# A change to a kernel

A Trainium2 kernel in Tile. Each change is traced through the code before it is run; then its result is given, and at the end why.

## The inputs

From the reference program:

~~~python
kernel_name = 'mk_cond_resid_d2_seqx_r2_135c8f'
~~~

The reference program's inputs, by name, type and shape:

~~~text
x: float32 [64, 128, 2048]
itok_B_0_15: int32 [64]
itok_B_78_3631: int32 [64]
L0_cond_weights: float32 [16, 128, 128]
L1_cond_log_dt: float32 [128]
L1_cond_C: float32 [128, 64, 2]
L1_cond_log_A_real: float32 [128, 64]
L1_cond_A_imag: float32 [128, 64]
L1_cond_D: float32 [128]
~~~

## The kernel

This version passes the check below. Lines that stand in the diff are not repeated here, as marked.

~~~python
import math
from contextlib import ExitStack
import numpy as np
import concourse.bass as bass
import concourse.tile as tile
from concourse import mybir
from concourse._compat import with_exitstack
from concourse.masks import make_identity
F32 = mybir.dt.float32
I32 = mybir.dt.int32
AF = mybir.ActivationFunctionType
ALU = mybir.AluOpType
PSUM = bass.MemoryType.PSUM
DRAM = bass.MemoryType.DRAM
P = 128
MAGIC = 12582912.0
MAGIC12 = 3072.0
TWO_PI = 6.283185
INV_2PI = 1.0 / (2.0 * math.pi)
INV_2PI_HI = round(INV_2PI * 2**14) / 2**14
INV_2PI_LO = INV_2PI - INV_2PI_HI
# ... lines 22 to 206 stand in the diff
    tc: tile.TileContext,
    x: bass.AP,
    cond: bass.AP,
    length: bass.AP,
    weights: bass.AP,
    log_dt: bass.AP,
    c_in: bass.AP,
    log_a_real: bass.AP,
    a_imag: bass.AP,
    d_in: bass.AP,
# ... lines 217 to 237 stand in the diff
    s0 = ctx.enter_context(tc.tile_pool(name="s0", bufs=6))
    dram = ctx.enter_context(tc.tile_pool(name="dram", bufs=1, space=DRAM))
    psp = ctx.enter_context(tc.tile_pool(name="psp", bufs=1, space=PSUM))
    scr = [dram.tile([P, C, HL], F32, tag=f"scr{s}", name=f"scr{s}") for s in range(NS)]
    kpad = dram.tile([C, KP], F32, tag="kpad", name="kpad")
    carry = dram.tile([NP, P, 2, B], F32, tag="carry", name="carry")
    w1d = dram.tile([S * C, C], F32, tag="w1d", name="w1d")
    rowid = const.tile([P, B], I32, tag="rowid", name="rowid")
    ident = const.tile([P, P], F32, tag="ident", name="ident")
    ptab = const.tile([P, NPAR, NP], F32, tag="ptab", name="ptab")
# ... lines 248 to 258 stand in the diff
        nc.sync.dma_start(xbs[s, n], src.rearrange("b c t -> c b t"))
    def weigh(s, b):
        w1s[s, b] = s0.tile([P, C], F32, tag="w1", name=f"w1_{s}_{b}")
# ... lines 262 to 410 stand in the diff
    NI = NS * NG
    def seg(i):
        return divmod(i, NG)
    def load(i):
        s, g = seg(i)
        xs[i] = big.tile([P, CG, HL], F32, tag="x", name=f"x_{i}")
        nc.sync.dma_start(xs[i], scr[s][:, g * CG : (g + 1) * CG, :])
    def weights_of(i):
        s, g = seg(i)
        tts[i] = s1.tile([P, CG, Q], F32, tag="tt", name=f"tt_{i}")
        row = kpad[g * CG : (g + 1) * CG, :]
        nc.gpsimd.dma_start(tts[i], bass.AP(row.tensor, row.offset, [[1, P], [KP, CG], [1, Q]]))
        pb = psp.tile([P, GP, 2, P], F32, tag="tr", name=f"pb_{i}", bufs=2)
        for d in range(GP):
            pair = g * GP + d
            for part in range(2):
# ... lines 427 to 439 stand in the diff
        first = ss[i][:, :, :, 0, 0, :]
        if s == 0:
            nc.gpsimd.memset(first, 0.0)
        else:
# ... lines 444 to 450 stand in the diff
            for c in range(2):
# ... lines 452 to 458 stand in the diff
        def times(row, new, src, own, d):
            pair = g * GP + d
            factor = ptab[:, row, pair : pair + 1]
            nc.vector.scalar_tensor_tensor(new[:, d, 0:2], src, factor, own[:, d, 0:2], ALU.mult, ALU.add)
        for m in range(max(lo, 1 if s == 0 else 0), min(hi, NQ if s < NS - 1 else NQ - 1)):
            f, k = divmod(m, KK)
            old, own = st[:, :, :, k, f, :], st[:, :, :, k + 1, f, :]
            new = st[:, :, :, 0, 1, :] if m == KK - 1 else own
            for d in range(GP):
                times(LR, new, old[:, d, 0:2], own, d)
                if d == 0:
                    nc.vector.tensor_scalar(old[:, :, 2], old[:, :, 0], -1.0, None, ALU.mult)
            for d in range(GP):
                times(LI, new, old[:, d, 1:3], new, d)
    def carry_on(i):
        s, g = seg(i)
# ... lines 475 to 488 stand in the diff
        pair = g * GP + d
        st = ss[i]
        e = es[pair // TP]
        for k in range(KK):
            for part in range(2):
                for c in range(2):
                    nc.tensor.matmul(
                        ys[i, d][:, c, k, :],
                        st[half[c], d, part, k, :, :].rearrange("p f b -> p (f b)"),
                        e[half[c], pair % TP, part, 0:Q],
                        start=False,
                        stop=(part == 1),
                        skip_group_check=True,
# ... lines 502 to 508 stand in the diff
    def store(i):
        s, g = seg(i)
        for f in range(2):
            t0 = s * SL + f * HL
            nc.sync.dma_start(out[:, g * CG : (g + 1) * CG, t0 : t0 + HL], xs[i][half[f]])
        del xs[i]
# ... lines 515 to 524 stand in the diff
            project(s, b, q, psp.tile([P, BK], F32, tag="tr", name=f"p0_{s}_{b}_{q}", bufs=2))
            done += 1
    def prepare(n):
        nonlocal begun, told
        while begun < min(n + BT * QB, len(pieces)):
            fetch(pieces[begun][0], pieces[begun][1] // BT)
            begun += BT * QB
        while told < min(n, len(pieces)):
            weigh(*pieces[told][:2])
# ... lines 534 to 555 stand in the diff
            scan(i + 1, 0, 2 if seg(i + 1)[0] == 0 else 1)
        for d in range(GP):
            if i >= 0:
                outputs(i, d)
            if nxt and d == 0:
                scan(i + 1, 2, 3) if seg(i + 1)[0] == 0 else scan(i + 1, 1, 2)
        if nxt:
# ... lines 563 to 575 stand in the diff
    "itok_B_78_3631",
    "L0_cond_weights",
    "L1_cond_log_dt",
    "L1_cond_C",
    "L1_cond_log_A_real",
    "L1_cond_A_imag",
    "L1_cond_D",
]
def kernel(**inputs):
    import concourse.bacc as bacc
    from concourse.bass_utils import run_bass_kernel_spmd
    nc = bacc.Bacc("TRN2", target_bir_lowering=False, num_devices=1)
    arrays, args = {}, []
    for name in _INS:
        a = np.ascontiguousarray(inputs[name])
        arrays[f"in_{name}_dram"] = a
        args.append(nc.dram_tensor(f"in_{name}_dram", a.shape, mybir.dt.from_np(a.dtype), kind="ExternalInput").ap())
    shape = arrays["in_x_dram"].shape
    args.append(nc.dram_tensor("out_0_dram", shape, F32, kind="ExternalOutput").ap())
    with tile.TileContext(nc) as tc:
        cond_resid_ssm_kernel(tc, *args)
    r = run_bass_kernel_spmd(nc, [arrays], core_ids=[0])
    return r.results[0]["out_0_dram"]
~~~

## The check

Each version is built for the chip and then run in the instruction-level simulator with its race detector on. The run must end, and the outputs must be finite and agree with the reference within bounds. A version can fail by a data race, a semaphore race, a deadlock, NaN or inf, wrong values, a read of memory that it has not written, or a refusal by the build. The simulator fills memory that was never written with NaN and refuses most reads of bytes that still belong to an earlier tile. Tile gives a tile its slot at its first write; tiles of one tag take their slots in the order in which the code first writes them, while other ready work may be reordered; a deadlock over slots is found when the kernel is built.

## Change 1, to the kernel above

~~~diff
--- before.py
+++ after.py
@@ -22,185 +22,268 @@
 LN2_HI = round(math.log(2.0) * 2**14) / 2**14
 LN2_LO = math.log(2.0) - LN2_HI
 LOG2E = 1.0 / math.log(2.0)
-DRE, FHI, FLO, CR, CI, LR, LI = range(7)
-NPAR = 7
+DRE, FHI, FLO, PHI, AMP, NAMP, LR, LI = range(8)
+NPAR = 8
 Q = 128
-NS = 2
-GP = 2
+SEGS = (1024, 1024)
 TP = 4
-def _frac(nc, t, k):
-    nc.vector.tensor_scalar(k, t, MAGIC, MAGIC, ALU.add, ALU.subtract)
-    nc.vector.tensor_tensor(t, t, k, ALU.subtract)
-def _exp(nc, pool, out, x, n, name):
-    k = pool.tile([P, n], F32, tag=f"{name}_k", name=f"{name}_k")
-    ki = pool.tile([P, n], I32, tag=f"{name}_ki", name=f"{name}_ki")
-    nc.vector.tensor_scalar(x, x, -87.0, 88.0, ALU.max, ALU.min)
-    nc.vector.tensor_scalar(k, x, LOG2E, MAGIC, ALU.mult, ALU.add)
-    nc.vector.tensor_scalar(k, k, MAGIC, None, ALU.subtract)
-    nc.vector.scalar_tensor_tensor(x, k, -LN2_HI, x, ALU.mult, ALU.add)
-    nc.vector.scalar_tensor_tensor(x, k, -LN2_LO, x, ALU.mult, ALU.add)
-    nc.vector.tensor_scalar(out, x, 1.0 / math.factorial(8), 1.0 / math.factorial(7), ALU.mult, ALU.add)
-    for d in range(6, -1, -1):
-        nc.vector.tensor_tensor(out, out, x, ALU.mult)
-        nc.vector.tensor_scalar(out, out, 1.0 / math.factorial(d), None, ALU.add)
-    nc.vector.tensor_scalar(ki, k, 127.0, float(2**23), ALU.add, ALU.mult)
-    nc.vector.tensor_tensor(out, out, ki.bitcast(F32), ALU.mult)
-def _parameters(nc, pool, psp, ptab, wk, ident, log_dt, c_in, log_a_real, a_imag, meanwhile):
-    N = a_imag.shape[1]
-    V = nc.vector
-    def new(name, n=N):
-        return pool.tile([P, n], F32, tag=name, name=name)
-    logs = new("logs", N + 1)
-    nc.scalar.dma_start(logs[:, 0:1], log_dt.rearrange("(h o) -> h o", o=1))
-    nc.scalar.dma_start(logs[:, 1 : N + 1], log_a_real)
-    aim = new("aim")
-    nc.scalar.dma_start(aim, a_imag)
-    cc = pool.tile([P, N, 2], F32, tag="cc", name="cc")
-    nc.scalar.dma_start(cc, c_in)
-    exps = new("exps", N + 1)
-    _exp(nc, pool, exps, logs, N + 1, "xl")
-    dt = exps[:, 0:1]
-    are = new("are")
-    V.tensor_scalar(are, exps[:, 1 : N + 1], -1.0, None, ALU.mult)
-    dre = new("dre")
-    V.tensor_scalar(dre, are, dt, None, ALU.mult)
-    dim = new("dim")
-    V.tensor_scalar(dim, aim, dt, None, ALU.mult)
-    hi, lo, fhi, flo = new("hi"), new("lo"), new("fhi"), new("flo")
-    V.tensor_scalar(lo, dim, 4097.0, None, ALU.mult)
-    V.tensor_tensor(hi, lo, dim, ALU.subtract)
-    V.tensor_tensor(hi, lo, hi, ALU.subtract)
-    V.tensor_tensor(lo, dim, hi, ALU.subtract)
-    V.tensor_scalar(fhi, dim, INV_2PI, MAGIC12, ALU.mult, ALU.add)
-    V.tensor_scalar(fhi, fhi, MAGIC12, None, ALU.subtract)
-    V.scalar_tensor_tensor(flo, hi, INV_2PI_HI, fhi, ALU.mult, ALU.subtract)
-    V.scalar_tensor_tensor(flo, lo, INV_2PI_HI, flo, ALU.mult, ALU.add)
-    V.scalar_tensor_tensor(flo, dim, INV_2PI_LO, flo, ALU.mult, ALU.add)
-    turns = pool.tile([P, 2, 2, N], F32, tag="turns", name="turns")
-    tk = pool.tile([P, 2, 2, N], F32, tag="tk", name="tk")
-    for i, steps in enumerate((1.0, float(Q))):
-        t, k = turns[:, i, 0, :], tk[:, i, 0, :]
-        V.tensor_scalar(t, fhi, steps, None, ALU.mult)
-        _frac(nc, t, k)
-        V.scalar_tensor_tensor(t, flo, steps, t, ALU.mult, ALU.add)
-        _frac(nc, t, k)
-        V.tensor_scalar(turns[:, i, 1, :], t, 0.25, None, ALU.add)
-        _frac(nc, turns[:, i, 1, :], tk[:, i, 1, :])
-    trig = pool.tile([P, 2, 2, N], F32, tag="trig", name="trig")
-    half = new("half")
-    meanwhile()
-    nc.scalar.activation(trig, turns, AF.Sin, scale=TWO_PI)
-    nc.scalar.activation(half, turns[:, 0, 0, :], AF.Sin, scale=TWO_PI / 2)
-    x, em = new("x"), new("em")
-    V.tensor_scalar(x, dre, -32.0, 1.0 / 64, ALU.max, ALU.mult)
-    V.tensor_scalar(em, x, 1.0 / math.factorial(9), 1.0 / math.factorial(8), ALU.mult, ALU.add)
+ATAN = [
+    c / (4 * math.pi)
+    for c in (
+        0.9999993329,
+        -0.3332985605,
+        0.1994653599,
+        -0.1390853351,
+        0.0964200441,
+        -0.0559098861,
+        0.0218612288,
+        -0.0040540580,
+    )
+]
+def _weave(*chains):
+    chains = list(chains)
+    while chains:
+        for chain in list(chains):
+            if chain in chains and next(chain, chain) is chain:
+                chains = [c for c in chains if c is not chain]
+            yield
+def _exp(V, out, x, k, ki):
+    V.tensor_scalar(x, x, -87.0, 88.0, ALU.max, ALU.min)
+    yield
+    V.tensor_scalar(k, x, LOG2E, MAGIC, ALU.mult, ALU.add)
+    yield
+    V.tensor_scalar(k, k, MAGIC, None, ALU.subtract)
+    yield
+    V.scalar_tensor_tensor(x, k, -LN2_HI, x, ALU.mult, ALU.add)
+    yield
+    V.scalar_tensor_tensor(x, k, -LN2_LO, x, ALU.mult, ALU.add)
+    yield
+    V.tensor_scalar(out, x, 1.0 / math.factorial(8), None, ALU.mult)
+    yield
+    V.tensor_scalar(ki, k, 127.0, float(2**23), ALU.add, ALU.mult)
     for d in range(7, 0, -1):
-        V.tensor_tensor(em, em, x, ALU.mult)
-        V.tensor_scalar(em, em, 1.0 / math.factorial(d), None, ALU.add)
-    V.tensor_tensor(em, em, x, ALU.mult)
-    for _ in range(6):
-        V.scalar_tensor_tensor(em, em, 2.0, em, ALU.add, ALU.mult)
-    zr, zi, tmp = new("zr"), new("zi"), new("tmp")
-    V.tensor_tensor(zr, em, trig[:, 0, 1, :], ALU.mult)
-    V.tensor_tensor(half, half, half, ALU.mult)
-    V.scalar_tensor_tensor(zr, half, -2.0, zr, ALU.mult, ALU.add)
-    V.scalar_tensor_tensor(zi, em, 1.0, trig[:, 0, 0, :], ALU.add, ALU.mult)
-    cr, ci = cc[:, :, 0], cc[:, :, 1]
-    nr, ni = new("nr"), new("ni")
-    V.tensor_tensor(nr, cr, zr, ALU.mult)
-    V.tensor_tensor(tmp, ci, zi, ALU.mult)
-    V.tensor_tensor(nr, nr, tmp, ALU.subtract)
-    V.tensor_tensor(ni, cr, zi, ALU.mult)
-    V.tensor_tensor(tmp, ci, zr, ALU.mult)
-    V.tensor_tensor(ni, ni, tmp, ALU.add)
-    big, ar, ai, den = new("big"), new("ar"), new("ai"), new("den")
-    V.tensor_scalar(big, aim, -1.0, None, ALU.mult)
-    V.tensor_tensor(big, big, aim, ALU.max)
-    V.scalar_tensor_tensor(big, are, -1.0, big, ALU.mult, ALU.max)
-    V.reciprocal(big, big)
-    V.tensor_tensor(ar, are, big, ALU.mult)
-    V.tensor_tensor(ai, aim, big, ALU.mult)
-    V.tensor_tensor(den, ar, ar, ALU.mult)
-    V.tensor_tensor(tmp, ai, ai, ALU.mult)
-    V.tensor_tensor(den, den, tmp, ALU.add)
-    V.reciprocal(den, den)
-    V.tensor_tensor(den, den, big, ALU.mult)
-    gr, gi = new("gr"), new("gi")
-    V.tensor_tensor(gr, nr, ar, ALU.mult)
-    V.tensor_tensor(tmp, ni, ai, ALU.mult)
-    V.tensor_tensor(gr, gr, tmp, ALU.add)
-    V.tensor_tensor(gr, gr, den, ALU.mult)
-    V.tensor_tensor(gi, ni, ar, ALU.mult)
-    V.tensor_tensor(tmp, nr, ai, ALU.mult)
-    V.tensor_tensor(gi, gi, tmp, ALU.subtract)
-    V.tensor_tensor(gi, gi, den, ALU.mult)
-    x2, s, r, i2, p, q = new("x2"), new("s"), new("r"), new("i2"), new("p"), new("q")
-    def root(y, x):
-        nc.scalar.activation(y, x, AF.Sqrt)
-        V.tensor_scalar(y, y, 1e-20, None, ALU.max)
-        V.reciprocal(tmp, y)
-        V.tensor_tensor(tmp, tmp, x, ALU.mult)
-        V.tensor_tensor(y, y, tmp, ALU.add)
-        V.tensor_scalar(y, y, 0.5, None, ALU.mult)
-    V.scalar_tensor_tensor(s, gr, -1.0, gr, ALU.mult, ALU.max)
-    V.scalar_tensor_tensor(p, gi, -1.0, gi, ALU.mult, ALU.max)
-    V.tensor_tensor(s, s, p, ALU.max)
-    V.tensor_scalar(s, s, 1e-30, None, ALU.max)
-    V.reciprocal(x2, s)
-    V.tensor_tensor(r, gr, x2, ALU.mult)
-    V.tensor_tensor(i2, gi, x2, ALU.mult)
-    V.tensor_scalar(s, s, 2.0, None, ALU.mult)
-    V.tensor_tensor(p, r, r, ALU.mult)
-    V.tensor_tensor(q, i2, i2, ALU.mult)
-    V.tensor_tensor(p, p, q, ALU.add)
-    root(q, p)
-    V.scalar_tensor_tensor(p, r, -1.0, r, ALU.mult, ALU.max)
-    V.tensor_tensor(x2, q, p, ALU.add)
-    V.tensor_scalar(x2, x2, 0.5, None, ALU.mult)
-    root(p, x2)
-    V.reciprocal(q, p)
-    V.scalar_tensor_tensor(q, q, 0.5, i2, ALU.mult, ALU.mult)
-    root(x2, s)
-    V.tensor_tensor(p, p, x2, ALU.mult)
-    V.tensor_tensor(q, q, x2, ALU.mult)
-    c1r, c1i = new("c1r"), new("c1i")
-    V.tensor_scalar(r, r, 0.0, None, ALU.is_lt)
-    V.tensor_tensor(tmp, q, p, ALU.subtract)
-    V.tensor_tensor(tmp, tmp, r, ALU.mult)
-    V.tensor_tensor(c1r, p, tmp, ALU.add)
-    V.tensor_tensor(c1i, q, tmp, ALU.subtract)
-    mag = pool.tile([P, N], F32, tag="mag2", name="mag2")
-    arg = pool.tile([P, N], F32, tag="arg2", name="arg2")
-    V.tensor_scalar(arg, dre, float(Q), None, ALU.mult)
-    _exp(nc, pool, mag, arg, N, "xm")
-    lr, li = new("lr"), new("li")
-    V.tensor_tensor(lr, mag, trig[:, 1, 1, :], ALU.mult)
-    V.tensor_tensor(li, mag, trig[:, 1, 0, :], ALU.mult)
-    rows = pool.tile([P, NPAR, 2, N], F32, tag="rows", name="rows")
-    for row, src, scale in (
-        (DRE, dre, 1.0),
-        (FHI, fhi, 1.0),
-        (FLO, flo, 1.0),
-        (CR, c1r, 1.0),
-        (CI, c1i, 1.0),
-        (LR, lr, 1.0),
-        (LI, li, 1.0),
-    ):
+        V.scalar_tensor_tensor(out, out, 1.0 / math.factorial(d), x, ALU.add, ALU.mult)
+        yield
+    V.scalar_tensor_tensor(out, out, 1.0, ki.bitcast(F32), ALU.add, ALU.mult)
+    yield
+class _Parameters:
+    def __init__(self, nc, pool, psp, ptab, wk, ident, log_dt, c_in, log_a_real, a_imag):
+        self.nc, self.V, self.psp, self.ptab, self.wk, self.ident = nc, nc.vector, psp, ptab, wk, ident
+        N = self.N = a_imag.shape[1]
+        self.pool = pool
+        self.logs = self.new("logs", N + 1)
+        nc.scalar.dma_start(self.logs[:, 0:1], log_dt.rearrange("(h o) -> h o", o=1))
+        nc.scalar.dma_start(self.logs[:, 1 : N + 1], log_a_real)
+        self.aim = self.new("aim")
+        nc.scalar.dma_start(self.aim, a_imag)
+        self.cc = pool.tile([P, N, 2], F32, tag="cc", name="cc")
+        nc.scalar.dma_start(self.cc, c_in)
+        self.exps = self.new("exps", N + 1)
+        self.dre, self.dim = self.new("dre"), self.new("dim")
+        self.fhi, self.flo = self.new("fhi"), self.new("flo")
+        self.turns = pool.tile([P, 2, 2, N], F32, tag="turns", name="turns")
+        self.trig = pool.tile([P, 2, 2, N], F32, tag="trig", name="trig")
+        self.half = self.new("half")
+        self.em, self.mag, self.den = self.new("em"), self.new("mag"), self.new("den")
+        self.ar, self.ai = self.new("ar"), self.new("ai")
+        self.gr, self.gi = self.new("gr"), self.new("gi")
+        self.phi = pool.tile([P, 2, N], F32, tag="phi", name="phi")
+        self.turn1 = pool.tile([P, 2, N], F32, tag="turn1", name="turn1")
+    def new(self, name, n=None, dtype=F32):
+        return self.pool.tile([P, n or self.N], dtype, tag=name, name=name)
+    def rates(self):
+        N, V = self.N, self.V
+        yield from _exp(V, self.exps, self.logs, self.new("xl_k", N + 1), self.new("xl_ki", N + 1, I32))
+        dt = self.exps[:, 0:1]
+        V.tensor_scalar(self.dim, self.aim, dt, None, ALU.mult)
+        yield
+        V.tensor_scalar(self.dre, self.exps[:, 1 : N + 1], dt, -1.0, ALU.mult, ALU.mult)
+        yield
+    def frequencies(self):
+        V, dim, fhi, flo, turns = self.V, self.dim, self.fhi, self.flo, self.turns
+        hi, lo = self.new("hi"), self.new("lo")
+        tk = self.pool.tile([P, 2, self.N], F32, tag="tk", name="tk")
+        V.tensor_scalar(lo, dim, 4097.0, None, ALU.mult)
+        yield
+        V.tensor_scalar(fhi, dim, INV_2PI, MAGIC12, ALU.mult, ALU.add)
+        V.tensor_tensor(hi, lo, dim, ALU.subtract)
+        yield
+        V.tensor_scalar(fhi, fhi, MAGIC12, None, ALU.subtract)
+        V.tensor_tensor(hi, lo, hi, ALU.subtract)
+        yield
+        V.tensor_scalar(turns[:, 0, 0, :], fhi, 1.0, None, ALU.mult)
+        V.tensor_scalar(turns[:, 0, 1, :], fhi, float(Q), None, ALU.mult)
+        V.tensor_tensor(lo, dim, hi, ALU.subtract)
+        yield
+        V.scalar_tensor_tensor(flo, hi, INV_2PI_HI, fhi, ALU.mult, ALU.subtract)
+        V.tensor_scalar(tk, turns[:, 0], MAGIC, MAGIC, ALU.add, ALU.subtract)
+        yield
+        V.scalar_tensor_tensor(flo, lo, INV_2PI_HI, flo, ALU.mult, ALU.add)
+        V.tensor_tensor(turns[:, 0], turns[:, 0], tk, ALU.subtract)
+        yield
+        V.scalar_tensor_tensor(flo, dim, INV_2PI_LO, flo, ALU.mult, ALU.add)
+        yield
+        for i, steps in enumerate((1.0, float(Q))):
+            V.scalar_tensor_tensor(turns[:, 0, i, :], flo, steps, turns[:, 0, i, :], ALU.mult, ALU.add)
+        yield
+        V.tensor_scalar(tk, turns[:, 0], MAGIC, MAGIC, ALU.add, ALU.subtract)
+        yield
+        V.tensor_tensor(turns[:, 0], turns[:, 0], tk, ALU.subtract)
+        yield
+        V.tensor_scalar(turns[:, 1], turns[:, 0], 0.25, None, ALU.add)
+        yield
+        V.tensor_scalar(tk, turns[:, 1], MAGIC, MAGIC, ALU.add, ALU.subtract)
+        yield
+        V.tensor_tensor(turns[:, 1], turns[:, 1], tk, ALU.subtract)
+        yield
+    def sines(self):
+        self.nc.scalar.activation(self.trig, self.turns, AF.Sin, scale=TWO_PI)
+        self.nc.scalar.activation(self.half, self.turns[:, 0, 0, :], AF.Sin, scale=TWO_PI / 2)
+    def decays(self):
+        V, x, em = self.V, self.new("x"), self.em
+        V.tensor_scalar(x, self.dre, -32.0, 1.0 / 64, ALU.max, ALU.mult)
+        yield
+        V.tensor_scalar(em, x, 1.0 / math.factorial(9), None, ALU.mult)
+        yield
+        for d in range(8, 0, -1):
+            V.scalar_tensor_tensor(em, em, 1.0 / math.factorial(d), x, ALU.add, ALU.mult)
+            yield
+        for _ in range(6):
+            V.scalar_tensor_tensor(em, em, 2.0, em, ALU.add, ALU.mult)
+            yield
+    def inverse(self):
+        V, are, aim = self.V, self.exps[:, 1 : self.N + 1], self.aim
+        big, tmp, ar, ai, den = self.new("big"), self.new("tmp0"), self.ar, self.ai, self.den
+        V.scalar_tensor_tensor(big, aim, -1.0, aim, ALU.mult, ALU.max)
+        yield
+        V.tensor_tensor(big, big, are, ALU.max)
+        yield
+        V.reciprocal(big, big)
+        yield
+        V.scalar_tensor_tensor(ar, are, -1.0, big, ALU.mult, ALU.mult)
+        V.tensor_tensor(ai, aim, big, ALU.mult)
+        yield
+        V.tensor_tensor(den, ar, ar, ALU.mult)
+        V.tensor_tensor(tmp, ai, ai, ALU.mult)
+        yield
+        V.tensor_tensor(den, den, tmp, ALU.add)
+        yield
+        V.reciprocal(den, den)
+        yield
+        V.tensor_tensor(den, den, big, ALU.mult)
+        yield
+    def decay_of_chunk(self):
+        arg = self.new("arg")
+        self.V.tensor_scalar(arg, self.dre, float(Q), None, ALU.mult)
+        yield
+        yield from _exp(self.V, self.mag, arg, self.new("xm_k"), self.new("xm_ki", None, I32))
+    def gains(self):
+        V, trig, half, em = self.V, self.trig, self.half, self.em
+        zr, zi, nr, ni = self.new("zr"), self.new("zi"), self.new("nr"), self.new("ni")
+        t1, t2, gr, gi = self.new("t1"), self.new("t2"), self.gr, self.gi
+        V.tensor_tensor(half, half, half, ALU.mult)
+        V.tensor_tensor(zr, em, trig[:, 1, 0, :], ALU.mult)
+        V.scalar_tensor_tensor(zi, em, 1.0, trig[:, 0, 0, :], ALU.add, ALU.mult)
+        V.scalar_tensor_tensor(zr, half, -2.0, zr, ALU.mult, ALU.add)
+        cr, ci = self.cc[:, :, 0], self.cc[:, :, 1]
+        V.tensor_tensor(t1, ci, zi, ALU.mult)
+        V.tensor_tensor(ni, cr, zi, ALU.mult)
+        V.tensor_tensor(nr, cr, zr, ALU.mult)
+        V.tensor_tensor(t2, ci, zr, ALU.mult)
+        V.tensor_tensor(nr, nr, t1, ALU.subtract)
+        V.tensor_tensor(ni, ni, t2, ALU.add)
+        V.tensor_tensor(gr, nr, self.ar, ALU.mult)
+        V.tensor_tensor(t2, nr, self.ai, ALU.mult)
+        V.tensor_tensor(t1, ni, self.ai, ALU.mult)
+        V.tensor_tensor(gi, ni, self.ar, ALU.mult)
+        V.tensor_tensor(gr, gr, t1, ALU.add)
+        V.tensor_tensor(gi, gi, t2, ALU.subtract)
+        V.tensor_tensor(gr, gr, self.den, ALU.mult)
+        V.tensor_tensor(gi, gi, self.den, ALU.mult)
+        yield
+    def phases(self):
+        V, gr, gi, phi = self.V, self.gr, self.gi, self.phi[:, 0, :]
+        a, b, z, zz = self.new("a"), self.new("b"), self.new("z"), self.new("zz")
+        sw, neg = self.new("sw"), self.new("neg")
+        V.scalar_tensor_tensor(a, gr, -1.0, gr, ALU.mult, ALU.max)
+        V.scalar_tensor_tensor(b, gi, -1.0, gi, ALU.mult, ALU.max)
+        yield
+        V.tensor_tensor(z, a, b, ALU.max)
+        V.tensor_tensor(sw, b, a, ALU.is_gt)
+        yield
+        V.tensor_scalar(z, z, 1e-30, None, ALU.max)
+        V.tensor_tensor(a, a, b, ALU.min)
+        yield
+        V.reciprocal(z, z)
+        yield
+        V.tensor_tensor(z, z, a, ALU.mult)
+        yield
+        V.tensor_tensor(zz, z, z, ALU.mult)
+        V.tensor_scalar(neg, gr, 0.0, None, ALU.is_lt)
+        yield
+        V.tensor_scalar(phi, zz, ATAN[7], None, ALU.mult)
+        yield
+        for d in range(6, 0, -1):
+            V.scalar_tensor_tensor(phi, phi, ATAN[d], zz, ALU.add, ALU.mult)
+            yield
+        V.scalar_tensor_tensor(phi, phi, ATAN[0], z, ALU.add, ALU.mult)
+        yield
+        for mirror, at in ((sw, 0.125), (neg, 0.25)):
+            V.tensor_scalar(a, phi, -2.0, at, ALU.mult, ALU.add)
+            yield
+            V.tensor_tensor(a, a, mirror, ALU.mult)
+            yield
+            V.tensor_tensor(phi, phi, a, ALU.add)
+            yield
+        V.tensor_scalar(a, gi, 0.0, -2.0, ALU.is_lt, ALU.mult)
+        yield
+        V.scalar_tensor_tensor(phi, a, 1.0, phi, ALU.add, ALU.mult)
+        yield
+        V.tensor_scalar(self.phi[:, 1, :], phi, 0.25, None, ALU.add)
+        yield
+    def phase_sines(self):
+        self.nc.scalar.activation(self.turn1, self.phi, AF.Sin, scale=TWO_PI)
+    def sizes(self):
+        V, gr, gi = self.V, self.gr, self.gi
+        sin, cos = self.turn1[:, 0, :], self.turn1[:, 1, :]
+        self.wr, self.wi = self.new("wr"), self.new("wi")
+        p, q, self.amp = self.new("p"), self.new("q"), self.new("amp")
+        V.tensor_tensor(p, sin, sin, ALU.mult)
+        V.tensor_tensor(q, sin, cos, ALU.mult)
+        yield
+        V.tensor_scalar(p, p, -4.0, 2.0, ALU.mult, ALU.add)
+        V.scalar_tensor_tensor(q, q, 4.0, gi, ALU.mult, ALU.mult)
+        yield
+        V.tensor_tensor(p, p, gr, ALU.mult)
+        yield
+        V.tensor_tensor(self.amp, p, q, ALU.add)
+        yield
+        V.tensor_tensor(self.wr, self.amp, cos, ALU.mult)
+        V.scalar_tensor_tensor(self.wi, self.amp, -1.0, sin, ALU.mult, ALU.mult)
+        yield
+    def steps_of_chunk(self):
+        self.lr, self.li = self.new("lr"), self.new("li")
+        self.V.tensor_tensor(self.lr, self.mag, self.trig[:, 1, 1, :], ALU.mult)
+        self.V.tensor_tensor(self.li, self.mag, self.trig[:, 0, 1, :], ALU.mult)
+        yield
+    def spread(self, name, *rows):
+        N, V = self.N, self.V
+        out = self.pool.tile([P, 4, 2, N], F32, tag=name, name=name)
+        for i, (src, scale) in enumerate(rows):
+            V.tensor_scalar(out[:, i], src.unsqueeze(1).to_broadcast([P, 2, N]), scale, None, ALU.mult)
+        return out
+    def lay(self, name, rows, n, to):
+        ps = self.psp.tile([P, 4, P], F32, tag="tr", name=name, bufs=2)
+        for k in range(n):
+            self.nc.tensor.transpose(ps[:, k, :], rows[:, k].rearrange("p a n -> p (a n)"), self.ident)
         for f in range(2):
-            V.tensor_scalar(rows[:, row, f, :], src, scale, None, ALU.mult)
-    for r0 in range(0, NPAR, 4):
-        n = min(4, NPAR - r0)
-        ps = psp.tile([P, 4, P], F32, tag="tr", name=f"ppar_{r0}", bufs=2)
-        for k in range(n):
-            nc.tensor.transpose(ps[:, k, :], rows[:, r0 + k, :, :].rearrange("p a n -> p (a n)"), ident)
-        for f in range(2):
-            lanes = slice(f * N, (f + 1) * N)
-            V.tensor_copy(ptab[lanes, r0 : r0 + n, :], ps[lanes, 0:n, f::2])
-    V.memset(wk, 0.0)
-    for f in range(2):
-        lanes = slice(f * N, (f + 1) * N)
-        V.tensor_copy(wk[lanes, 0, :, f], ptab[lanes, CR, :])
-        V.tensor_scalar(wk[lanes, 1, :, f], ptab[lanes, CI, :], -1.0, None, ALU.mult)
+            lanes = slice(f * self.N, (f + 1) * self.N)
+            got = ps[lanes, 0:n, :].rearrange("p k (j f d) -> p f k j d", f=2, d=2)[:, f]
+            self.V.tensor_copy(to(lanes, f, n), got)
+    def row(self, r0):
+        return lambda lanes, f, n: self.ptab[lanes, r0 : r0 + n, :].rearrange("p k (j d) -> p k j d", d=2)
+    def weight(self, lanes, f, n):
+        return self.wk[lanes, 0:n, :, f].rearrange("p k (j d) -> p k j d", d=2)
 @with_exitstack
 def cond_resid_ssm_kernel(
     ctx: ExitStack,
@@ -217,21 +300,25 @@
     out: bass.AP,
 ):
     nc = tc.nc
+    ctx.enter_context(tc.manual_schedule())
     B, C, L = x.shape
     S = weights.shape[0]
     N = a_imag.shape[1]
-    SL = L // NS
+    NS = len(SEGS)
+    SL = SEGS[0]
     HL = SL // 2
     KK = HL // Q
     NQ = 2 * KK
     BK = 512
     NP = C // 2
+    GP = 8 // KK
     NG = NP // GP
     CG = 2 * GP
     NT = NP // TP
     NE = Q + 1
     KP = 2 * Q
-    assert C == P == Q and B == P // 2 and N == P // 2 and KK * P == BK and TP * Q == BK
+    assert sum(SEGS) == L and set(SEGS) == {SL} and KK == 4
+    assert C == P == Q and B == P // 2 and N == P // 2 and TP * Q == BK
     const = ctx.enter_context(tc.tile_pool(name="const", bufs=1))
     tab = ctx.enter_context(tc.tile_pool(name="tab", bufs=1))
     big = ctx.enter_context(tc.tile_pool(name="big", bufs=9))
@@ -248,11 +335,15 @@
     wk = const.tile([P, 2, NP, 2], F32, tag="wk", name="wk")
     drow = const.tile([2, NP], F32, tag="drow", name="drow")
     quarter = const.tile([P, 1], F32, tag="quarter", name="quarter")
-    nc.vector.memset(quarter, math.pi / 2)
     steps = const.tile([P, NE], F32, tag="steps", name="steps")
     mask = const.tile([P, NS, HL], I32, tag="mask", name="mask")
     xbs, w1s = {}, {}
     BT = 2
+    QB = SL // BK
+    RAW = 8
+    AHEAD = 8
+    WAHEAD = 4
+    w_rows = weights.rearrange("s c d -> (s c) d")
     def fetch(s, n):
         xbs[s, n] = big.tile([P, BT, SL], F32, tag="x", name=f"xb_{s}_{n}")
         src = x[n * BT : (n + 1) * BT, :, s * SL : (s + 1) * SL]
@@ -262,149 +353,185 @@
         nc.gpsimd.indirect_dma_start(
             out=w1s[s, b],
             out_offset=None,
-            in_=w1d,
+            in_=w_rows if s == 0 and b < RAW else w1d,
             in_offset=bass.IndirectOffsetOnAxis(ap=rowid[:, b : b + 1], axis=0),
         )
+    def add_one(b):
+        nc.vector.tensor_tensor(w1s[0, b], w1s[0, b], ident, ALU.add)
     def project(s, b, q, ps):
         n, r = divmod(b, BT)
         own = xbs[s, n][:, r, :]
         cols = slice(q * BK, (q + 1) * BK)
         nc.tensor.matmul(ps, w1s[s, b], own[:, cols], start=True, stop=True)
         nc.scalar.copy(own[:, cols], ps)
-        if q == SL // BK - 1:
+        if q == QB - 1:
             to = scr[s].rearrange("(f b) c t -> b c f t", f=2)[b]
             nc.scalar.dma_start(to, own.rearrange("c (f t) -> c f t", f=2))
             del w1s[s, b]
             if r == BT - 1:
                 del xbs[s, n]
-    AHEAD = 8
-    WARM = 6
-    WAHEAD = 4
     def batch0(b):
         if b % BT == 0 and b // BT + AHEAD < B // BT:
             fetch(0, b // BT + AHEAD)
         if b + WAHEAD < B:
             weigh(0, b + WAHEAD)
         ps = psp.tile([P, 2, BK], F32, tag="y", name=f"p0_0_{b}", bufs=2)
-        for q in range(SL // BK):
+        for q in range(QB):
             project(0, b, q, ps[:, q])
+    V = nc.vector
     with tc.tile_pool(name="setup", bufs=1) as setup:
         ci = setup.tile([P, B], I32, tag="ci", name="ci")
         nc.sync.dma_start(ci, cond.rearrange("(o b) -> o b", o=1).to_broadcast([P, B]))
-        wall = setup.tile([P, S, C], F32, tag="wall", name="wall")
-        nc.sync.dma_start(wall, weights.rearrange("s c d -> c s d"))
-        for n in range(AHEAD):
-            fetch(0, n)
-        make_identity(nc, ident)
+        par = _Parameters(nc, setup, psp, ptab, wk, ident, log_dt, c_in, log_a_real, a_imag)
         chi = setup.tile([P, 1], I32, tag="chi", name="chi")
         chf = setup.tile([P, 1], F32, tag="chf", name="chf")
         nc.gpsimd.iota(chi, [[0, 1]], base=0, channel_multiplier=1)
-        nc.vector.tensor_copy(chf, chi)
+        make_identity(nc, ident)
+        wall = setup.tile([P, S, C], F32, tag="wall", name="wall")
+        for n in range(AHEAD):
+            fetch(0, n)
+            if n == 2:
+                nc.sync.dma_start(wall, weights.rearrange("s c d -> c s d"))
         cf = setup.tile([P, B], F32, tag="cf", name="cf")
         ck = setup.tile([P, B], F32, tag="ck", name="ck")
-        nc.vector.tensor_copy(cf, ci)
-        nc.vector.tensor_scalar(ck, cf, 0.0, float(S), ALU.is_lt, ALU.mult)
-        nc.vector.tensor_tensor(cf, cf, ck, ALU.add)
-        nc.vector.tensor_scalar(cf, cf, 0.0, float(S - 1), ALU.max, ALU.min)
-        nc.vector.tensor_scalar(cf, cf, float(C), chf, ALU.mult, ALU.add)
-        nc.vector.tensor_copy(rowid, cf)
-        nc.vector.tensor_tensor(wall, wall, ident.unsqueeze(1).to_broadcast([P, S, C]), ALU.add)
-        nc.gpsimd.dma_start(w1d.rearrange("(s c) d -> c s d", s=S), wall)
+        V.tensor_copy(chf, chi)
+        V.memset(quarter, math.pi / 2)
+        V.memset(wk, 0.0)
+        zero = setup.tile([P, Q], F32, tag="zero", name="zero")
+        V.memset(zero, 0.0)
+        V.tensor_copy(cf, ci)
+        V.tensor_scalar(ck, cf, 0.0, float(S), ALU.is_lt, ALU.mult)
+        V.tensor_tensor(cf, cf, ck, ALU.add)
+        V.tensor_scalar(cf, cf, 0.0, float(S - 1), ALU.max, ALU.min)
+        V.tensor_scalar(cf, cf, float(C), chf, ALU.mult, ALU.add)
+        V.tensor_copy(rowid, cf)
+        for b in range(WAHEAD):
+            weigh(0, b)
+        li = setup.tile([P, 1], I32, tag="li", name="li")
+        with nc.allow_non_contiguous_dma(reason="128 gains and 64 lengths"):
+            nc.scalar.dma_start(
+                drow.rearrange("c (j d) -> c j d", d=2), d_in.rearrange("(j c d) -> c j d", c=2, d=2)
+            )
+            for f in range(2):
+                nc.scalar.dma_start(li[f * B : (f + 1) * B, :], length.rearrange("(b o) -> b o", o=1))
+        nc.scalar.dma_start(kpad[:, Q:KP], zero)
         stepi = setup.tile([P, NE], I32, tag="stepi", name="stepi")
         ti = setup.tile([P, HL], I32, tag="ti", name="ti")
         nc.gpsimd.iota(stepi, [[-1, NE]], base=Q, channel_multiplier=0)
         nc.gpsimd.iota(ti, [[1, HL]], base=0, channel_multiplier=0)
-        for b in range(WAHEAD):
-            weigh(0, b)
-        li = setup.tile([P, 1], I32, tag="li", name="li")
-        with nc.allow_non_contiguous_dma(reason="128 gains and 64 lengths"):
-            nc.scalar.dma_start(drow, d_in.rearrange("(p c) -> c p", c=2))
-            for f in range(2):
-                nc.scalar.dma_start(li[f * B : (f + 1) * B, :], length.rearrange("(b o) -> b o", o=1))
-        zero = setup.tile([P, Q], F32, tag="zero", name="zero")
-        nc.vector.memset(zero, 0.0)
-        nc.scalar.dma_start(kpad[:, Q:KP], zero)
-        def meanwhile():
-            for b in range(WARM):
-                batch0(b)
-        _parameters(nc, setup, psp, ptab, wk, ident, log_dt, c_in, log_a_real, a_imag, meanwhile)
-        nc.vector.tensor_scalar(drow, drow, 1.0, None, ALU.add)
-        nc.vector.tensor_copy(steps, stepi)
+        def run(chain, n=None):
+            for _ in chain if n is None else zip(range(n), chain):
+                pass
         lf = setup.tile([P, 1], F32, tag="lf", name="lf")
         tf = setup.tile([P, HL], F32, tag="tf", name="tf")
-        nc.vector.tensor_copy(lf, li)
-        nc.vector.tensor_copy(tf, ti)
-        nc.vector.tensor_scalar(tf[B:P], tf[B:P], float(HL), None, ALU.add)
-        for s in range(NS):
-            if s:
-                nc.vector.tensor_scalar(tf, tf, float(SL), None, ALU.add)
-            nc.vector.tensor_scalar(mask[:, s, :], tf, lf, None, ALU.is_lt)
+        def masks():
+            V.tensor_scalar(drow, drow, 1.0, None, ALU.add)
+            V.tensor_copy(lf, li)
+            V.tensor_copy(steps, stepi)
+            yield
+            V.tensor_copy(tf, ti)
+            yield
+            V.tensor_scalar(tf[B:P], tf[B:P], float(HL), None, ALU.add)
+            yield
+            for s in range(NS):
+                if s:
+                    V.tensor_scalar(tf, tf, float(SL), None, ALU.add)
+                    yield
+                V.tensor_scalar(mask[:, s, :], tf, lf, None, ALU.is_lt)
+                yield
+        making = par.rates()
+        for b in range(3):
+            run(making, 5)
+            add_one(b)
+        run(making)
+        freq = par.frequencies()
+        others = _weave(par.decays(), par.decay_of_chunk(), par.inverse())
+        run(_weave(freq, others), 10)
+        add_one(3)
+        batch0(0)
+        batch0(1)
+        run(_weave(freq, others), 12)
+        add_one(4)
+        run(freq)
+        t1 = par.spread("rows1", (par.dre, 1.0), (par.fhi, 1.0), (par.flo, 1.0))
+        add_one(5)
+        batch0(2)
+        batch0(3)
+        par.sines()
+        run(others, 12)
+        par.lay("ppar_1", t1, 3, par.row(DRE))
+        add_one(6)
+        V.tensor_tensor(wall, wall, ident.unsqueeze(1).to_broadcast([P, S, C]), ALU.add)
+        nc.gpsimd.dma_start(w1d.rearrange("(s c) d -> c s d", s=S), wall)
+        add_one(7)
+        batch0(4)
+        run(others)
+        run(par.gains())
+        batch0(5)
+        run(_weave(par.phases(), masks(), par.steps_of_chunk()))
+        batch0(6)
+        batch0(7)
+        par.phase_sines()
+        t2 = par.spread("rows2", (par.phi[:, 0, :], 1.0))
+        batch0(8)
+        par.lay("ppar_2", t2, 1, par.row(PHI))
+        run(par.sizes())
+        t3 = par.spread("rows3", (par.amp, 1.0), (par.amp, -1.0), (par.lr, 1.0), (par.li, 1.0))
+        batch0(9)
+        par.lay("ppar_3", t3, 4, par.row(AMP))
+        t4 = par.spread("rows4", (par.wr, 1.0), (par.wi, 1.0))
+        par.lay("ppar_4", t4, 2, par.weight)
     es = [tab.tile([P, TP, 2, NE], F32, tag=f"e{g}", name=f"e_{g}") for g in range(NT)]
-    def sizes(g):
+    ts, ks = {}, {}
+    def par_of(row, g, i):
+        return ptab[:, row, g * TP + i : g * TP + i + 1]
+    def exps(g):
         for i in range(TP):
-            p = g * TP + i
-            nc.scalar.activation(es[g][:, i, 0, :], steps, AF.Exp, scale=ptab[:, DRE, p : p + 1])
-    def table(g):
-        e = es[g]
-        t = tab.tile([P, 2, TP, NE], F32, tag="t", name=f"t_{g}")
-        k = tab.tile([P, TP, NE], F32, tag="k", name=f"k_{g}")
-        def par(row, i):
-            return ptab[:, row, g * TP + i : g * TP + i + 1]
+            nc.scalar.activation(es[g][:, i, 0, :], steps, AF.Exp, scale=par_of(DRE, g, i))
+    def angles(g):
+        t = ts[g] = tab.tile([P, 2, TP, NE], F32, tag="t", name=f"t_{g}")
+        a, r = t[:, 0], t[:, 1]
         for i in range(TP):
-            nc.vector.tensor_scalar(t[:, 0, i, :], steps, par(FHI, i), None, ALU.mult)
-        yield
-        _frac(nc, t[:, 0], k)
-        yield
+            V.tensor_scalar(a[:, i, :], steps, par_of(FHI, g, i), None, ALU.mult)
+        V.tensor_scalar(r, a, MAGIC, MAGIC, ALU.add, ALU.subtract)
+        V.tensor_tensor(a, a, r, ALU.subtract)
         for i in range(TP):
-            nc.vector.scalar_tensor_tensor(t[:, 0, i, :], steps, par(FLO, i), t[:, 0, i, :], ALU.mult, ALU.add)
-        yield
-        _frac(nc, t[:, 0], k)
-        yield
-        nc.vector.scalar_tensor_tensor(t[:, 1], t[:, 0], -1.0, t[:, 0], ALU.mult, ALU.max)
-        yield
-        nc.scalar.activation(t[:, 0], t[:, 0], AF.Sin, scale=TWO_PI)
-        nc.scalar.activation(t[:, 1], t[:, 1], AF.Sin, bias=quarter, scale=-TWO_PI)
-        yield
-        for f in range(2):
-            nc.vector.tensor_tensor(t[:, f], t[:, f], e[:, :, 0, :], ALU.mult)
-            yield
-        stt = nc.vector.scalar_tensor_tensor
-        for i in range(TP):
-            sin, cos = t[:, 0, i, :], t[:, 1, i, :]
-            nc.vector.tensor_scalar(k[:, i, :], sin, par(CI, i), None, ALU.mult)
-            nc.vector.tensor_scalar(sin, sin, par(CR, i), None, ALU.mult)
-            stt(e[:, i, 0, :], cos, par(CR, i), k[:, i, :], ALU.mult, ALU.subtract)
-            stt(e[:, i, 1, :], cos, par(CI, i), sin, ALU.mult, ALU.add)
-            yield
-        pk = psp.tile([2, TP, Q], F32, tag="tr", name=f"pk_{g}", bufs=2)
+            V.tensor_scalar(r[:, i, :], steps, par_of(FLO, g, i), par_of(PHI, g, i), ALU.mult, ALU.add)
+        V.tensor_tensor(a, a, r, ALU.add)
+        V.tensor_scalar(r, a, MAGIC, MAGIC, ALU.add, ALU.subtract)
+        V.tensor_tensor(a, a, r, ALU.subtract)
+        V.scalar_tensor_tensor(r, a, -1.0, a, ALU.mult, ALU.max)
+    def sines(g):
+        nc.scalar.activation(ts[g][:, 0], ts[g][:, 0], AF.Sin, scale=TWO_PI)
+        nc.scalar.activation(ts[g][:, 1], ts[g][:, 1], AF.Sin, bias=quarter, scale=-TWO_PI)
+    def tables(g):
+        V.tensor_tensor(es[g][:, :, 1, :], ts[g][:, 0], es[g][:, :, 0, :], ALU.mult)
+        V.tensor_tensor(es[g][:, :, 0, :], ts[g][:, 1], es[g][:, :, 0, :], ALU.mult)
+        del ts[g]
+    def lags(g):
+        pk = ks[g] = psp.tile([2, TP, Q], F32, tag="tr", name=f"pk_{g}", bufs=2)
         for i in range(TP):
             for part in range(2):
-                nc.tensor.matmul(
-                    pk[:, i, :], wk[:, part, g * TP + i, :], e[:, i, part, 1:NE], start=(part == 0), stop=(part == 1)
-                )
+                w = wk[:, part, g * TP + i, :]
+                nc.tensor.matmul(pk[:, i, :], w, es[g][:, i, part, 1:NE], start=(part == 0), stop=(part == 1))
+    def keep_lags(g):
         krow = tab.tile([2, TP, Q], F32, tag="krow", name=f"krow_{g}")
-        nc.scalar.copy(krow, pk)
-        yield
+        nc.scalar.copy(krow, ks[g])
+        ks[g] = krow
+    def store_lags(g):
+        krow = ks.pop(g)
         last = krow[:, :, Q - 1]
-        nc.vector.tensor_tensor(last, last, drow[:, g * TP : (g + 1) * TP], ALU.add)
+        V.tensor_tensor(last, last, drow[:, g * TP : (g + 1) * TP], ALU.add)
         h0 = 2 * g * TP
-        nc.gpsimd.dma_start(kpad[h0 : h0 + 2 * TP, 0:Q].rearrange("(p c) q -> c p q", c=2), krow)
-        yield
-    def tables():
-        for g in range(NT):
-            yield from table(g)
-    making = tables()
-    def advance(n):
-        for _ in range(n):
-            next(making, None)
-    advance(5)
-    for b in range(WARM, B):
-        batch0(b)
-        if b - WARM < NT // 2:
-            sizes(2 * (b - WARM))
-            sizes(2 * (b - WARM) + 1)
-        else:
-            advance(4)
+        to = kpad[h0 : h0 + 2 * TP, 0:Q].rearrange("(j c d) q -> c j d q", c=2, d=2)
+        nc.gpsimd.dma_start(to, krow.rearrange("c (j d) q -> c j d q", d=2))
+    plan = {}
+    for g in range(NT):
+        a = 13 + 5 * g // 2
+        for lag, step in enumerate((angles, sines, tables, lags, keep_lags, store_lags)):
+            plan.setdefault(a + lag, []).insert(0, (step, g))
+        early = 10 + g if g < 4 else 12 + 10 * (g // 4) + g % 4 // 2
+        plan.setdefault(early, []).append((exps, g))
     s1 = ctx.enter_context(tc.tile_pool(name="s1", bufs=2))
     xs, us, ss, bts, tts, ys = {}, {}, {}, {}, {}, {}
     half = [slice(0, B), slice(B, P)]
@@ -427,13 +554,16 @@
                 nc.tensor.transpose(pb[:, d, part, :], es[pair // TP][:, pair % TP, part, 1:NE], ident)
         bts[i] = s1.tile([P, GP, 2, P], F32, tag="bt", name=f"bt_{i}")
         nc.scalar.copy(bts[i], pb)
-    def turn(i, c):
-        u = s1.tile([P, KK, P], F32, tag="u", name=f"u_{i}_{c}", bufs=CG + 2)
-        tr = psp.tile([P, KK, P], F32, tag="tr", name=f"tr_{i}_{c}", bufs=2)
+    def channel(n):
+        return n % 2 * 2 + n // 2
+    def turn(i, n):
+        c = channel(n)
+        u = s1.tile([P, KK, P], F32, tag="u", name=f"u_{i}_{n}", bufs=CG + 2)
+        tr = psp.tile([P, KK, P], F32, tag="tr", name=f"tr_{i}_{n}", bufs=2)
         for k in range(KK):
             nc.tensor.transpose(tr[:, k, :], xs[i][:, c, k * Q : (k + 1) * Q], ident)
         nc.scalar.copy(u, tr)
-        us[i, c] = u
+        us[i, n] = u
     def states(i):
         s, g = seg(i)
         ss[i] = s1.tile([P, GP, 3, KK + 1, 2, B], F32, tag="s", name=f"s_{i}", bufs=2)
@@ -444,7 +574,8 @@
             for d in range(GP):
                 nc.gpsimd.dma_start(first[:, d, 0:2], carry[g * GP + d])
     def inputs(i, d):
-        last = seg(i)[0] == NS - 1
+        s, g = seg(i)
+        last = s == NS - 1
         nv = BK - B if last else BK
         for part in range(2):
             v = psp.tile([P, BK], F32, tag="v", name=f"v_{i}_{d}_{part}", bufs=2)
@@ -452,7 +583,8 @@
                 rhs = us[i, 2 * d + c].rearrange("p k r -> p (k r)")
                 nc.tensor.matmul(v[half[c], 0:nv], bts[i][:, d, part, half[c]], rhs[:, 0:nv], start=True, stop=True)
             own = ss[i][:, d, part, 1:, :, :].rearrange("p k f b -> p (k f b)")
-            nc.scalar.activation(own[:, 0:nv], v[:, 0:nv], AF.Copy, scale=(1.0 if part == 0 else -1.0))
+            row = ptab[:, (AMP, NAMP)[part], g * GP + d : g * GP + d + 1]
+            nc.scalar.activation(own[:, 0:nv], v[:, 0:nv], AF.Copy, scale=row)
     def scan(i, lo, hi):
         s, g = seg(i)
         st = ss[i]
@@ -475,14 +607,14 @@
         if s < NS - 1:
             for d in range(GP):
                 nc.gpsimd.dma_start(carry[g * GP + d], ss[i][:, d, 0:2, KK, 1, :])
-    def inside(i, c):
-        if c % 2 == 0:
-            ys[i, c // 2] = psp.tile([P, 2, KK, Q], F32, tag="y", name=f"y_{i}_{c}", bufs=2)
-        y = ys[i, c // 2][:, c % 2]
-        u = us.pop((i, c))
+    def inside(i, n):
+        if n % 2 == 0:
+            ys[i, n // 2] = psp.tile([P, 2, KK, Q], F32, tag="y", name=f"y_{i}_{n}", bufs=2)
+        y = ys[i, n // 2][:, n % 2]
+        u = us.pop((i, n))
         for k in range(KK):
             nc.tensor.matmul(
-                y[:, k, :], u[:, k, :], tts[i][:, c, :], start=(k == 0), stop=False, skip_group_check=True
+                y[:, k, :], u[:, k, :], tts[i][:, channel(n), :], start=(k == 0), stop=False, skip_group_check=True
             )
     def outputs(i, d):
         s, g = seg(i)
@@ -502,7 +634,7 @@
                     )
         keep_k = mask[:, s, :].rearrange("r (k t) -> r k t", k=KK)
         nc.vector.copy_predicated(
-            xs[i][:, 2 * d : 2 * d + 2, :].rearrange("r c (k t) -> r c k t", k=KK),
+            xs[i][:, d::2, :].rearrange("r c (k t) -> r c k t", k=KK),
             keep_k.unsqueeze(1).to_broadcast([P, 2, KK, Q]),
             ys.pop((i, d))[:, :, :, ::-1],
         )
@@ -515,10 +647,10 @@
     SPAN = 28
     QB = SL // BK
     pieces = [(s, b, q) for s in range(1, NS) for b in range(B) for q in range(QB)]
+    FILL = 12
     begun = told = done = 0
     def due(i):
-        s, k = divmod(max(i, 0), NG)
-        return min(len(pieces), s * B * QB + min(B * QB, B * QB * k // SPAN))
+        return min(len(pieces), FILL + (len(pieces) - FILL) * (i + 1) // SPAN)
     def some(n):
         nonlocal begun, told, done
         for s, b, q in pieces[done : done + n]:
@@ -534,22 +666,21 @@
             told += QB
     def iteration(i):
         nxt = i + 1 < NI
-        if i + 2 < NI and i >= 0:
-            load(i + 2)
+        if i + 3 < NI:
+            load(i + 3)
         if nxt:
             weights_of(i + 1)
             states(i + 1)
         prepare(due(i + 1))
         quota = due(i) - done
-        for c in range(CG):
+        for n in range(CG):
             if nxt:
-                turn(i + 1, c)
+                turn(i + 1, n)
             if i >= 0:
-                inside(i, c)
-            some(quota * (c + 1) // CG - quota * c // CG)
+                inside(i, n)
+            some(quota * (n + 1) // CG - quota * n // CG)
         if i >= 0:
             carry_on(i)
-        advance(4)
         if nxt:
             for d in range(GP):
                 inputs(i + 1, d)
@@ -563,13 +694,18 @@
             scan(i + 1, 3 if seg(i + 1)[0] == 0 else 2, NQ)
         if i >= 0:
             store(i)
-    load(0)
-    load(1)
-    iteration(-1)
-    with tc.manual_schedule():
-        for i in range(NI):
-            iteration(i)
-    assert next(making, None) is None
+    for b in range(10, B):
+        batch0(b)
+        for step, g in plan.get(b, ()):
+            step(g)
+        if b >= 60:
+            prepare(b - 59)
+    prepare(8)
+    for i in range(3):
+        load(i)
+    some(8)
+    for i in range(-1, NI):
+        iteration(i)
 _INS = [
     "x",
     "itok_B_0_15",
~~~

### Trace

1. Hunks, in order.
- Parameter helpers become generators and a class. `_weave` interleaves chains. `NPAR` goes to 8, with rows PHI, AMP and NAMP.
- `ctx.enter_context(tc.manual_schedule())` now covers the whole kernel. `SEGS` replaces `NS`, and `GP = 8 // KK` is 2.
- Weights: the first 8 batches gather from raw `w_rows` and get `add_one`; the others read `w1d`. Tag "w1" has 6 slots.
- Setup interleaves chains with `batch0(0)` to `batch0(9)`. The `lay` calls use PSUM tag "tr".
- The table generator is split into `angles, sines, tables, lags, keep_lags, store_lags`, placed by `plan`. The tags are "t" and "krow" in pool `tab`, "tr" in PSUM, and `es`. Tag "k" is gone.
- Main loop: `channel(n)`, scale from `ptab`, `xs[i][:, d::2, :]`, `load(i + 3)`, `due`, and a tail that runs batches with `plan`.

2. Do the new chains compute the old quantities? `_exp` starts at x/8!, folds d = 7..1 as (out + 1/d!)·x, then (out + 1)·2^k: the same polynomial. `decays` folds 8..1 from x/9!, equal to the old form. `phases` gives atan2/(4π): mirrors at 0.125 and 0.25, sign by (a + 1)·phi. `sizes` gives 2cos(2θ)·gr + 2sin(2θ)·gi = 2|g|. The tables carry phase θ each, so their product carries 2θ, and AMP is applied once, in `inputs`. `wr = amp·cos` and `wi = -amp·sin` match the real part needed by `lags`. The arithmetic closes.

3. Does `run(chain, n)` lose a step? `zip(range(n), chain)` exhausts the range first, so no extra pull is made. Dropping an outer `_weave` does not close `freq` or `others`, which stay named. `run(freq)` precedes `spread` and `sines`, and `run(others)` precedes `gains`, so every operand has a writer.

4. Channel order: `lay` splits columns as (j f d), so pair 2j+d on half f is channel 4j+2f+d. `channel(2d+c)` gives 0, 2, 1, 3 for n = 0..3, that is 2c+d. `xs[i][:, d::2, :]` picks channels d and d+2. `drow` and the `kpad` store use (j c d). All agree. The `kpad` store now has four unmergeable dims on its DRAM side (2, 2, 2, 128); the Trainium skill does not say a limit that refuses it, so it stays a small open risk.

5. Weights. `weigh(0..3)` come before `add_one(0..3)`. `batch0(0)` and `batch0(1)` issue `weigh(4)` and `weigh(5)`, filling 6 slots, and their projections release two. `batch0(2)` and `batch0(3)` issue 6 and 7; `add_one(6)` and `add_one(7)` follow. `weigh(8)` sits in `batch0(4)`, after the `w1d` store. Every raw batch gets its identity before its matmul, and no slot wait points forward.

6. PSUM: "tr" 2 banks, "y" 2 × 2 banks, "v" 2 banks, 8 in all. Setup's `lay` tiles are each consumed at once. In the tail `pk` is written in one batch and read in the next, with two "tr" slots; space suffices there.

7. Tags "t" and "krow": `tab = ctx.enter_context(tc.tile_pool(name="tab", bufs=1))`, and `t = ts[g] = tab.tile([P, 2, TP, NE], F32, tag="t", ...)` gives no bufs of its own, so there is one slot. Do lifetimes of two groups overlap? The position is `a = 13 + 5 * g // 2`, which is 13, 15, 18, 20, 23, ... and 50 for g = 15. `angles` sits at a, `sines` at a+1, `tables` at a+2.
- g = 0: angles at b = 13, sines at 14, tables at 15.
- g = 1: angles at b = 15, sines at 16, tables at 17.
- g = 2: angles at 18, after tables of group 1 at 17.
So b = 15 holds both `tables(0)` and `angles(1)`, and their order within that list decides.

8. The list is built by `plan.setdefault(a + lag, []).insert(0, (step, g))`. The loop over g runs upward. Group 0 first puts `(tables, 0)` in `plan[15]`; group 1 then inserts `(angles, 1)` at index 0. The list is [(angles, 1), (tables, 0)]. `exps` for groups 0 to 3 land at 10 to 13 and do not alter it. The run `for step, g in plan.get(b, ())` therefore calls `angles(1)` first.

9. Follow it as the machine would. At b = 15 `angles(1)` makes `t_1` and first writes it with `V.tensor_scalar(a[:, i, :], steps, ...)` on VectorE. That write needs the only "t" slot, which `t_0` holds. `t_0` is still to be read by `tables(0)`: `V.tensor_tensor(es[g][:, :, 1, :], ts[g][:, 0], ...)` and the next line. Those come later in the code and on the same engine. VectorE is strict FIFO according to the Trainium skill's PSUM page, so nothing behind the stalled write can start. Could reordering rescue it? The kernel now enters `tc.manual_schedule()` at its top, so the code's order is kept. In the old code `yield from table(g)` finished each group before the next one's `t`, so the situation did not arise.

10. Is it confined to one place? g = 2 to 3 repeats it: a = 18, then 20, with `tables(2)` and `angles(3)` both at b = 20. Every even group does this. Tag "krow" does not: `keep_lags(0)` at 17 and `store_lags(0)` at 18, and `keep_lags(1)` is at 19.

11. Remaining places. `for i in range(3): load(i)` and then `iteration(-1)` calls `load(2)` again: a second `x_2` replaces the first, which has only its own DMA write, so it costs a slot and a transfer. Last plan step is at b = 55, below 64. `prepare(1)` at b = 60 fetches segment 1 after the last fetch of segment 0 at b = 46. SBUF in the main phase shrinks by the dropped "k".

12. Weighing: the slot cycle between `angles(1)` and `tables(0)` is certain under the written order and is found while the kernel is built, before any simulation. The four-dim DMA is only a possible rival. The forecast is a deadlock over the single "t" slot.

Verdict before the run: it deadlocks (chance of passing: 5 in 100).

### Result

The version deadlocked.

~~~text
DeadlockException: Deadlock detected!
Tile t_1_631 (needed by I-632, InstTensorScalarPtr from kernel.py::495) is waiting for a slot of tag 't' of pool 'tab' (bufs=1); all of that tag's slots are held by t_0_588.
Tile xb_0_17_685 (needed by I-686, InstDMACopy from kernel.py::350) is waiting for a slot of tag 'x' of pool 'big' (bufs=9); all of that tag's slots are held by xb_0_10_321, xb_0_11_428, xb_0_12_453, xb_0_13_532, xb_0_14_562, xb_0_15_607, xb_0_16_648, xb_0_8_228, xb_0_9_272.
If the tiles on a line above must be live at the same time, raise bufs= for their tag or give some of them another tag.
  line 731, in kernel: with tile.TileContext(nc) as tc:
~~~

## Trying a fix

Steps 7 to 9 found this fault. The message's `t_1_631` is the write in `angles(1)`, and `t_0_588`, holder of the only 't' slot, still awaits `tables(0)`. The 'x' line, `xb_0_17_685` behind nine held tiles, is a consequence: `sines(1)` blocks ScalarE ahead of batch 17's copies from `xb_0_8_228`.

~~~diff
--- before.py
+++ after.py
@@ -530,5 +530,5 @@
         a = 13 + 5 * g // 2
         for lag, step in enumerate((angles, sines, tables, lags, keep_lags, store_lags)):
-            plan.setdefault(a + lag, []).insert(0, (step, g))
+            plan.setdefault(a + lag, []).append((step, g))
         early = 10 + g if g < 4 else 12 + 10 * (g // 4) + g % 4 // 2
         plan.setdefault(early, []).append((exps, g))
~~~

With appending, `plan[15]` runs `tables(0)` before `angles(1)`, and every even group's `tables` likewise precedes the next `angles`. Steps of different groups in one batch share no other data, so their new order is safe. "krow" and "tr" stay within 1 and 2 slots, and no space is added. The tail peaks at 9 of 9 "x" slots by the printed counts. What remains is a numerical or later fault that the deadlock hid, which seems less likely than a pass. Chance of passing: 86 in 100.

The patched version was refused by the build.

~~~text
ValueError: Unable to balance aps with more than 3 dims for APs kpad_76 and krow_0_681 with shapes [2, 2, 2, 128] and [2, 4, 1, 128]; aps [[512, 2], [1024, 2], [256, 2], [1, 128]] and [[512, 2], [128, 4], [1, 1], [1, 128]]
  Generated at kernel.py:527
  line 731, in kernel: with tile.TileContext(nc) as tc:
~~~

### A second try, on top of the first

The run no longer reports the deadlock: the first cause is gone, and a fault behind it shows, the risk left open in step 4. The refusal names the DMA of `store_lags`, `kpad_76` against `krow_0_681`. The change's view `"(j c d) q -> c j d q"` gives `kpad` the shape [2, 2, 2, 128] with steps 512, 1024, 256 and 1. No neighbouring pair merges, since j steps 1024 where d spans 512, and c steps 512 where j spans 2048, so four dims remain. The message allows 3. The old `"(p c) q -> c p q"` had three. A repair must keep the rows and cut a dim: one DMA per d leaves c, j, q on both sides. The `drow` load, the other new (j c d) view, has only c, j, d.

~~~diff
--- before.py
+++ after.py
@@ -525,5 +525,7 @@
         h0 = 2 * g * TP
         to = kpad[h0 : h0 + 2 * TP, 0:Q].rearrange("(j c d) q -> c j d q", c=2, d=2)
-        nc.gpsimd.dma_start(to, krow.rearrange("c (j d) q -> c j d q", d=2))
+        own = krow.rearrange("c (j d) q -> c j d q", d=2)
+        for d in range(2):
+            nc.gpsimd.dma_start(to[:, :, d, :], own[:, :, d, :])
     plan = {}
     for g in range(NT):
~~~

Each DMA now pairs shapes [2, 2, 128] on both sides, with steps 512, 1024, 1 in `kpad` and 512, 256, 1 in `krow`, within three dims. The two write disjoint rows and together cover the eight rows of the group. Tile orders both before the readers of `kpad` and before the next `krow`, so no race is expected. The DMA count for lags doubles to 32. The chief remaining risk is a fault in the simulation, which has not yet run. Chance of passing: 83 in 100.

The patched version passed the check.

The run confirms order and DMA split together; `append` alone ended in the refusal. The patch cures both faults for the check, though the patched version was not run on a chip. It gives up no part of the change, only a single lag store per group. `for i in range(3)` still doubles `load(2)`, harmless in this run. The first try's "batch 17's copies from `xb_0_8_228`" is false: `nc.scalar.copy(own[:, cols], ps)` reads `ps` and writes into that tile.

## Why change 1 failed

The first rule, from the message and the code: where the code's order is kept, the last use of a one-slot tag's old tile must come before the new tile's first write when both are on the same engine.

The second, from the refusal: a DMA whose two sides still need more than 3 dims in common, once neighbouring dims are merged, is not built.

On a chip. The build stops while the instructions are being ordered, so no program exists and nothing reaches a chip.

The trace in hindsight. Steps 7 to 9 decided the first result: the shared position 15, the list order made by `insert(0, ...)`, and the single `t` slot.

Step 9's reading of `tc.manual_schedule()` as keeping the code's order rested on a builder behaviour that the printed text does not define; the message agrees with it.

Step 4 counted the four unmergeable dims rightly but weighed them as a small risk. The first try's run showed them to be a second fault, which the deadlock had hidden.

To carry over. When a staged plan lets two groups meet at one position, list the steps at that position in the order they run, and, where the code's order is kept, check for each one-slot tag that the old tile's last use comes before the new tile's first write. An `insert(0, ...)` in a loop with rising index puts the later group's step first. When a change reorders a DMA's view, count the dims that do not merge on each side; here more than 3 were refused.
